# Tidying of a two-layer graph network kernel in raw Bass: constants, SBUF view bounds, semaphore declarations, gather helpers and loop step counts

A Trainium2 kernel in raw Bass, reviewed for correctness before it was run.

## The reference

~~~python
import numpy as np
import jax
import jax.numpy as jnp
def _softmax(x, axis=-1):
    return jax.nn.softmax(x, axis=axis)
def _gelu(x):
    return jax.nn.gelu(x, approximate=True)
def _silu(x):
    return jax.nn.silu(x)
def _sigmoid(x):
    return jax.nn.sigmoid(x)
def _layernorm(x, axis=-1, eps=1e-05):
    m = jnp.mean(x, axis=axis, keepdims=True)
    v = jnp.var(x, axis=axis, keepdims=True)
    return (x - m) / jnp.sqrt(v + eps)
def _scatter_add(tgt, idx, src, axis=0):
    return tgt.at[idx].add(src)
def _segment_sum(src, seg, n):
    return jax.ops.segment_sum(src, seg, n)
kernel_name = 'mk_gnn_preln_d2_gnn_r64_707eb5'
def setup_inputs(seed: int=0):
    np.random.seed(seed)
    _w = jnp.asarray
    def _rec_inputs():
        import jax
        import jax.numpy as jnp
        _gk = jax.random.key(seed)
        x = -0.0005121 + 1.001 * jax.random.normal(jax.random.fold_in(_gk, 1), (100000, 32), jnp.float32)
        src = jax.random.randint(jax.random.fold_in(_gk, 2), (50000,), 0, 100000, jnp.int32)
        dst = jnp.minimum((100000 * jax.random.uniform(jax.random.fold_in(_gk, 3), (50000,)) ** 2.0).astype(jnp.int32), 99999)
        _o = jnp.argsort(dst, stable=True)
        src = src[_o]
        dst = dst[_o]
        edge_attr_2 = jax.random.uniform(jax.random.fold_in(_gk, 11), (50000, 2), jnp.float32, 0.0, 1)
        return (x, src, dst, edge_attr_2)
    x, src, dst, edge_attr_2 = _rec_inputs()
    def _L0_gnn_setup():
        import jax, jax.numpy as jnp
        import numpy as np
        N_NODES = 100000
        N_EDGES = 50000
        IN_CH = 32
        OUT_CH = 32
        DIM = 2
        KSIZE = 3
        def _basis(pseudo):
            p = jnp.clip(pseudo, 0.0, 1.0)
            grid = jnp.linspace(0.0, 1.0, KSIZE, dtype=p.dtype)
            dist = jnp.abs(p[:, :, None] - grid[None, None, :])
            b = jnp.maximum(1.0 - dist * (KSIZE - 1), 0.0)
            basis = jnp.einsum('ea,eb->eab', b[:, 0], b[:, 1])
            return basis.reshape(p.shape[0], -1)
        key = jax.random.key(seed)
        k1, k2, k3, k4, k5, k6 = jax.random.split(key, 6)
        x = jax.random.normal(k1, (N_NODES, IN_CH), dtype=jnp.float32)
        pseudo = jax.random.uniform(k2, (N_EDGES, DIM), dtype=jnp.float32)
        weight = jax.random.normal(k3, (KSIZE * KSIZE, IN_CH, OUT_CH), dtype=jnp.float32) / np.sqrt(IN_CH)
        root_w = jax.random.normal(k4, (OUT_CH, IN_CH), dtype=jnp.float32) / np.sqrt(IN_CH)
        root_b = jax.random.normal(k5, (OUT_CH,), dtype=jnp.float32) * 0.01
        edge_index = jax.random.randint(k6, (2, N_EDGES), 0, N_NODES, dtype=jnp.int64)
        return {'x': x, 'pseudo': pseudo, 'weight': weight, 'root_w': root_w, 'root_b': root_b, 'edge_index': edge_index}
    _L0_gnn_all = _L0_gnn_setup()
    _L0_gnn_in = {k: v for k, v in _L0_gnn_all.items() if k in ('weight', 'root_w', 'root_b')}
    del _L0_gnn_all
    def _L1_gnn_setup():
        import jax, jax.numpy as jnp
        import numpy as np
        H, C = (8, 32)
        N, E = (100000, 25000)
        NEG_SLOPE = 0.2
        LN_EPS = 1e-05
        def layer_norm(x, g, b):
            mu = jnp.mean(x, axis=-1, keepdims=True)
            var = jnp.mean((x - mu) ** 2, axis=-1, keepdims=True)
            return (x - mu) * jax.lax.rsqrt(var + LN_EPS) * g + b
        def gat_conv(x, edge_index, W_gat, att_src, att_dst, bias_gat):
            n = x.shape[0]
            loops = jnp.arange(n, dtype=edge_index.dtype)
            ei = jnp.concatenate([edge_index, jnp.stack([loops, loops])], axis=1)
            src, dst = (ei[0], ei[1])
            xp = (x @ W_gat).reshape(n, H, C)
            a_src = jnp.einsum('nhc,hc->nh', xp, att_src)
            a_dst = jnp.einsum('nhc,hc->nh', xp, att_dst)
            alpha = jax.nn.leaky_relu(a_src[src] + a_dst[dst], NEG_SLOPE)
            m = jax.ops.segment_max(alpha, dst, num_segments=n)
            ea = jnp.exp(alpha - m[dst])
            denom = jax.ops.segment_sum(ea, dst, num_segments=n)
            attn = ea / (denom[dst] + 1e-16)
            msg = xp[src] * attn[..., None]
            out = jax.ops.segment_sum(msg, dst, num_segments=n)
            return out.mean(axis=1) + bias_gat
        key = jax.random.key(seed)
        ks = jax.random.split(key, 8)
        x = jax.random.normal(ks[0], (N, C), dtype=jnp.float32)
        edge_index = jax.random.randint(ks[1], (2, E), 0, N, dtype=jnp.int64)
        s = 1.0 / np.sqrt(C)
        W_gat = jax.random.normal(ks[2], (C, H * C), dtype=jnp.float32) * s
        att_src = jax.random.normal(ks[3], (H, C), dtype=jnp.float32) * s
        att_dst = jax.random.normal(ks[4], (H, C), dtype=jnp.float32) * s
        bias_gat = jnp.zeros((C,), jnp.float32)
        w1 = jax.random.normal(ks[5], (C, 128), dtype=jnp.float32) * s
        b1 = jnp.zeros((128,), jnp.float32)
        w2 = jax.random.normal(ks[6], (128, C), dtype=jnp.float32) / np.sqrt(128)
        b2 = jnp.zeros((C,), jnp.float32)
        g1 = jnp.ones((C,), jnp.float32)
        be1 = jnp.zeros((C,), jnp.float32)
        g2 = jnp.ones((C,), jnp.float32)
        be2 = jnp.zeros((C,), jnp.float32)
        return dict(x=x, edge_index=edge_index, W_gat=W_gat, att_src=att_src, att_dst=att_dst, bias_gat=bias_gat, w1=w1, b1=b1, w2=w2, b2=b2, g1=g1, be1=be1, g2=g2, be2=be2)
    _L1_gnn_all = _L1_gnn_setup()
    _L1_gnn_in = {k: v for k, v in _L1_gnn_all.items() if k in ('W_gat', 'att_src', 'att_dst', 'bias_gat', 'w1', 'b1', 'w2', 'b2', 'g1', 'be1', 'g2', 'be2')}
    del _L1_gnn_all
    return {'x': x, 'src': src, 'dst': dst, 'edge_attr_2': edge_attr_2, 'L0_gnn_weight': _L0_gnn_in['weight'], 'L0_gnn_root_w': _L0_gnn_in['root_w'], 'L0_gnn_root_b': _L0_gnn_in['root_b'], 'L1_gnn_W_gat': _L1_gnn_in['W_gat'], 'L1_gnn_att_src': _L1_gnn_in['att_src'], 'L1_gnn_att_dst': _L1_gnn_in['att_dst'], 'L1_gnn_bias_gat': _L1_gnn_in['bias_gat'], 'L1_gnn_w1': _L1_gnn_in['w1'], 'L1_gnn_b1': _L1_gnn_in['b1'], 'L1_gnn_w2': _L1_gnn_in['w2'], 'L1_gnn_b2': _L1_gnn_in['b2'], 'L1_gnn_g1': _L1_gnn_in['g1'], 'L1_gnn_be1': _L1_gnn_in['be1'], 'L1_gnn_g2': _L1_gnn_in['g2'], 'L1_gnn_be2': _L1_gnn_in['be2']}
def reference(x, src, dst, edge_attr_2, L0_gnn_weight, L0_gnn_root_w, L0_gnn_root_b, L1_gnn_W_gat, L1_gnn_att_src, L1_gnn_att_dst, L1_gnn_bias_gat, L1_gnn_w1, L1_gnn_b1, L1_gnn_w2, L1_gnn_b2, L1_gnn_g1, L1_gnn_be1, L1_gnn_g2, L1_gnn_be2):
    import jax
    import jax.numpy as jnp
    def _L0_gnn_ref(x, pseudo, weight, root_w, root_b, edge_index):
        import jax, jax.numpy as jnp
        import numpy as np
        N_NODES = 100000
        N_EDGES = 50000
        IN_CH = 32
        OUT_CH = 32
        DIM = 2
        KSIZE = 3
        def _basis(pseudo):
            p = jnp.clip(pseudo, 0.0, 1.0)
            grid = jnp.linspace(0.0, 1.0, KSIZE, dtype=p.dtype)
            dist = jnp.abs(p[:, :, None] - grid[None, None, :])
            b = jnp.maximum(1.0 - dist * (KSIZE - 1), 0.0)
            basis = jnp.einsum('ea,eb->eab', b[:, 0], b[:, 1])
            return basis.reshape(p.shape[0], -1)
        row, col = (edge_index[0], edge_index[1])
        basis = _basis(pseudo)
        messages = jnp.einsum('ek,ei,kio->eo', basis, x[row], weight)
        out = jnp.zeros((x.shape[0], weight.shape[2]), dtype=x.dtype).at[col].add(messages)
        degree = jnp.zeros((x.shape[0],), dtype=x.dtype).at[col].add(jnp.ones_like(col, dtype=x.dtype))
        out = out / jnp.maximum(degree, 1.0)[:, None]
        out = out + x @ root_w.T + root_b
        return out
    def _L1_gnn_ref(x, edge_index, W_gat, att_src, att_dst, bias_gat, w1, b1, w2, b2, g1, be1, g2, be2):
        import jax, jax.numpy as jnp
        import numpy as np
        H, C = (8, 32)
        N, E = (100000, 25000)
        NEG_SLOPE = 0.2
        LN_EPS = 1e-05
        def layer_norm(x, g, b):
            mu = jnp.mean(x, axis=-1, keepdims=True)
            var = jnp.mean((x - mu) ** 2, axis=-1, keepdims=True)
            return (x - mu) * jax.lax.rsqrt(var + LN_EPS) * g + b
        def gat_conv(x, edge_index, W_gat, att_src, att_dst, bias_gat):
            n = x.shape[0]
            loops = jnp.arange(n, dtype=edge_index.dtype)
            ei = jnp.concatenate([edge_index, jnp.stack([loops, loops])], axis=1)
            src, dst = (ei[0], ei[1])
            xp = (x @ W_gat).reshape(n, H, C)
            a_src = jnp.einsum('nhc,hc->nh', xp, att_src)
            a_dst = jnp.einsum('nhc,hc->nh', xp, att_dst)
            alpha = jax.nn.leaky_relu(a_src[src] + a_dst[dst], NEG_SLOPE)
            m = jax.ops.segment_max(alpha, dst, num_segments=n)
            ea = jnp.exp(alpha - m[dst])
            denom = jax.ops.segment_sum(ea, dst, num_segments=n)
            attn = ea / (denom[dst] + 1e-16)
            msg = xp[src] * attn[..., None]
            out = jax.ops.segment_sum(msg, dst, num_segments=n)
            return out.mean(axis=1) + bias_gat
        h = gat_conv(x, edge_index, W_gat, att_src, att_dst, bias_gat)
        h = layer_norm(h + x, g1, be1)
        ff = jax.nn.relu(h @ w1 + b1) @ w2 + b2
        return layer_norm(ff + h, g2, be2)
    edge_index = jnp.stack([src, dst])
    h = jnp.maximum(_layernorm(x, axis=-1), 0.0)
    x = x + _L0_gnn_ref(h, edge_attr_2, L0_gnn_weight, L0_gnn_root_w, L0_gnn_root_b, edge_index)
    h = jnp.maximum(_layernorm(x, axis=-1), 0.0)
    x = x + _L1_gnn_ref(h, edge_index, L1_gnn_W_gat, L1_gnn_att_src, L1_gnn_att_dst, L1_gnn_bias_gat, L1_gnn_w1, L1_gnn_b1, L1_gnn_w2, L1_gnn_b2, L1_gnn_g1, L1_gnn_be1, L1_gnn_g2, L1_gnn_be2)
    return x
_drawn_inputs = setup_inputs
def setup_inputs(seed=0):
    import zlib
    import numpy as np
    out = dict(_drawn_inputs(seed))
    spreads = {'L1_gnn_bias_gat': (0.0, 0.1),
     'L1_gnn_b1': (0.0, 0.375),
     'L1_gnn_b2': (0.0, 0.1),
     'L1_gnn_g1': (1.0, 0.2),
     'L1_gnn_be1': (0.0, 0.1),
     'L1_gnn_g2': (1.0, 0.2),
     'L1_gnn_be2': (0.0, 0.1)}
    factors = {'L0_gnn_root_b': 6.909, 'L1_gnn_att_src': 3.348, 'L1_gnn_att_dst': 8.0}
    for name, (base, spread) in spreads.items():
        noise = np.random.default_rng([zlib.crc32(name.encode()), seed]).standard_normal(out[name].shape)
        drawn = base * np.exp(spread * noise) if base else spread * noise
        out[name] = jnp.asarray(drawn.astype(out[name].dtype))
    for name, factor in factors.items():
        out[name] = (out[name] * factor).astype(out[name].dtype)
    return out
~~~

## The kernel before

This version passed the check below.

Parts that the change does not touch are left out, as marked.

~~~python
import concourse.bass as bass
from concourse import mybir
from concourse.alu_op_type import AluOpType as ALU
from contextlib import ExitStack
F32 = mybir.dt.float32
I32 = mybir.dt.int32
ACT = mybir.ActivationFunctionType
AX = mybir.AxisListType
N, E, F, H, HID, KS = 100000, 50000, 32, 8, 128, 9
P = 125
TN = N // P
NB, NJ, CE = 5, 5, 16
SE = NJ * CE
TE = NB * SE
NC = NB * NJ
CN = TN // NC
W = CE * F
G = CE // 4
GF = 4 * F
WT = G * P
EPS = 1e-5
SLOPE = 0.2
DMAS = 16 * CE
N_BOOT = 6 * 4 + 2 + 2 + 2 + 3
UNITS = {"C": 4, "B": 3, "D": 3}
FIRST = {"C": 0, "B": 20, "D": 35}
OUT_DONE = [NB * 32 + 16 * NB * sum(j < n for n in UNITS.values()) for j in range(NJ)]
CREDIT = 4
class Uses:
    def __init__(self, depth=1):
        self.depth, self.base, self.n = depth, 0, 0
    def next(self):
        self.at = self.base + self.n
        self.room = self.at + CREDIT - min(self.n, self.depth - 1)
        bank = self.n % self.depth
        self.n += 1
        return self.at, bank
    def loop(self, b, per):
        self.first = self.base + self.n
        self.base, self.n = self.first + b * per, 0
    def end(self, times, per):
        assert self.n == per, (self.n, per)
        self.base, self.n = self.first + times * per, 0
    def restart(self):
        self.base, self.n = self.base + self.n, 0
DIFF_T = (0, 3, 0, 3, 0)
NORMED = (2, 0)
HE = (0, 3, 4, 0, 3)
def waves(name, before):
    out = []
    for w in range(NJ if name else 2):
        wave = {}
        for part, lag in (("n3", 2), ("n2", 1), ("n1", 0), ("e2", 1), ("e1", 0)):
            back = w < lag
            phase, j = (before, w - lag + NJ) if back else (name, w - lag)
            if phase and (phase != "C" if part[0] == "e" else j < UNITS[phase]):
                wave[part] = (phase, j, back)
        out.append(wave)
    return out
PER = {name: dict(t=3 * n + (name != "C") * NJ * (3 if name == "B" else 2), c=3 * n + (name != "C") * NJ * 2, f=4 * n,
                  n=3 * n + (name != "C") * NJ, steps=4 * n + {"C": 2 * NJ, "B": 3 * NJ, "D": 3 * NJ + 1}[name])
       for name, n in UNITS.items()}
LOADED = [NB * 16 * (1 + sum(j < n for n in UNITS.values())) for j in range(NJ)]
def gnn_program(nc, x, src, dst, edge_attr, w0, root_w, root_b, w_gat, att_src, att_dst, bias_gat,
                w1, b1, w2, b2, g1, be1, g2, be2, out):
    x1_table = nc.dram_tensor("x1_table", [N + E, F], F32, kind="Internal").ap()
    x1_plain = nc.dram_tensor("x1_plain", [P, TN * F], F32, kind="Internal").ap()
    x1_dst = nc.dram_tensor("x1_dst", [NC, P, W], F32, kind="Internal").ap()
    base_dst = nc.dram_tensor("base_dst", [NC, P, W], F32, kind="Internal").ap()
    x_rows = x.rearrange("(p t) f -> p (t f)", p=P)
    x1_rows = x1_table[0:N, :].rearrange("(p t) f -> p (t f)", p=P)
    spare_rows = x1_table[N:N + E, :].rearrange("(c p s) f -> c p (s f)", c=NC, p=P)
    out_rows = out.rearrange("(p t) f -> p (t f)", p=P)
    edge_slots = lambda a: a.rearrange("(b p s) -> p b s", b=NB, p=P)
    with ExitStack() as ctx:
        sb = lambda name, shape, dt=F32: ctx.enter_context(nc.sbuf_tensor(name, shape, dt))
        ps = lambda name: ctx.enter_context(nc.psum_tensor(name, [128, 512], F32))
        sem = lambda name: ctx.enter_context(nc.semaphore(name))
        region1 = sb("region1", [128, TE * F])
        region2 = sb("region2", [128, TE * F])
        msgs = region1
        beta = region1[:, 0:H * TE]
        self_logit = region1[:, H * TE:2 * H * TE]
        denom = region1[:, 2 * H * TE:3 * H * TE]
        masked = region1[:, 3 * H * TE:4 * H * TE]
        weighted = region1[:, 3 * H * TE:3 * H * TE + 2048]
        basis = region2[:, 0:TE * KS]
        products = region2[:, TE * KS:TE * KS + 2 * KS * GF]
        w0_bd = region2[:, 5904:5904 + KS * GF]
        attr = region1[:, 0:800]
        hats = region1[:, 800:3200]
        row_f = region1[0:33, 3200:3200 + 2 * NB * P]
        row_s = region1[0:1, 4500:4500 + 2 * NB * P]
        whole = region1[0:33, 5800:5800 + NB * P]
        row_i = region1[0:1, 6500:6500 + 2 * NB * P].bitcast(I32)
        dst_i = region1[:, 7800:7800 + TE].bitcast(I32)
        dst_f = region1[:, 8200:8200 + TE]
        att = region1[:, 8600:8600 + 2 * H * F].rearrange("p (k c) -> p k c", k=2)
        gat = region1[:, 9200:9200 + H * F]
        diff = region2
        ring = sb("ring", [128, NJ, W])
        index = sb("index", [128, NJ, CE], I32)
        index_out = sb("index_out", [128, NJ, CE], I32)
        nodes = sb("nodes", [128, NJ, 2 * W])
        xT = sb("xT", [128, 3, WT]); hT = sb("hT", [128, 5, WT])
        sq = sb("sq", [128, 4, W]); hrow = sb("hrow", [128, 4, W])
        var = sb("var", [128, 4, CE]); std = sb("std", [128, 4, CE]); rstd = sb("rstd", [128, 4, CE])
        hid = sb("hid", [128, 4, WT])
        stage = sb("stage", [128, W])
        ident = sb("ident", [128, 128]); ident_bias = sb("ident_bias", [128, 128]); center = sb("center", [128, GF])
        root_bd = sb("root_bd", [128, GF])
        gat_bd = sb("gat_bd", [128, H * GF])
        base_bd = sb("base_bd", [128, GF])
        att_vec = sb("att_vec", [128, 2 * H])
        att_bd = sb("att_bd", [128, 4, 2 * H]); src_bd = sb("src_bd", [128, 4, H])
# ... lines 116 to 119 left out
        g2_b = sb("g2_b", [128, F]); be2_b = sb("be2_b", [128, F])
        cont = sb("cont", [128, TE]); cont_next = sb("cont_next", [128, TE])
        head = sb("head", [128, TE]); tail = sb("tail", [128, TE])
        degree = sb("degree", [128, TE])
        scatter_to = sb("scatter_to", [128, TE], I32)
        row_cont = sb("row_cont", [33, NB * P]); row_pass = sb("row_pass", [33, NB * P])
        row_pass_back = sb("row_pass_back", [33, NB * P])
        tails = sb("tails", [128, NB * (F + 1)]); tails_row = sb("tails_row", [33, 1 + P])
        carry_in = sb("carry_in", [33, P]); carry_row = sb("carry_row", [128, P]); carry_last = sb("carry_last", [33, 1])
        carry = sb("carry", [128, NB * (F + 1)])
        next_i = sb("next_i", [128, NB], I32)
        rows = hid[:, :, :].rearrange("p t w -> p (t w)")
        a_tails, a_in, a_carry = rows[0:F + 1, 0:1 + NB * P], rows[0:F + 1, 640:640 + NB * P], rows[0:F + 1, 1280:1280 + NB * P]
        flat = nodes[0:H, :, :].rearrange("p j w -> p (j w)")
        s_ends, s_in, s_carry = flat[:, 0:1 + 2 * NB * P], (flat[:, 1280:1280 + NB * P], flat[:, 1920:1920 + NB * P]), \
            (flat[:, 2560:2560 + NB * P], flat[:, 3200:3200 + NB * P])
        T = [ps(f"T{i}") for i in range(2)]
        C = [ps(f"C{i}") for i in range(2)]
        V = [ps(f"V{i}") for i in range(4)]
        VE = [V[0], V[1], C[1], T[1]]
        edges_in = sem("edges_in"); ends_in = sem("ends_in")
        boot_dma = sem("boot_dma"); boot_pool = sem("boot_pool"); boot_dve = sem("boot_dve")
        boot_pe = sem("boot_pe"); boot_act = sem("boot_act")
        ring_dma = [sem(f"ring_dma{j}") for j in range(NJ)]
        index_in = [sem(f"index_in{j}") for j in range(NJ)]
        ring_used = sem("ring_used")
        ring_saved = [sem(f"ring_saved{j}") for j in range(NJ)]
        ring_filled = sem("ring_filled")
        nodes_in = [sem(f"nodes_in{j}") for j in range(NJ)]
        nodes_ready = sem("nodes_ready")
        rows_kept = sem("rows_kept")
        base_ready = sem("base_ready")
        rows_used = sem("rows_used")
        nodes_out = [sem(f"nodes_out{j}") for j in range(NJ)]
        spare_zero = sem("spare_zero")
        t_ready = sem("t_ready"); t_done = sem("t_done")
        c_ready = sem("c_ready"); c_done = sem("c_done")
        v_ready = sem("v_ready"); v_done = sem("v_done")
        f_ready = sem("f_ready"); f_done = sem("f_done")
        sq_ready = sem("sq_ready"); var_ready = sem("var_ready"); std_ready = sem("std_ready")
        dve_step = sem("dve_step")
        tails_ready = sem("tails_ready"); carry_ready = sem("carry_ready")
        exp_ready = sem("exp_ready")
        cleared = sem("cleared")
        exp_in = sem("exp_in")
        softmax_done = sem("softmax_done")
        sum_ready = sem("sum_ready")
        row_ready = sem("row_ready")
        stage_ready = sem("stage_ready"); msgs_done = sem("msgs_done")
        block = ctx.enter_context(nc.Block())
        unit = lambda t, k: t[0:P, k, :]
        BOOT = 0
        @block.sync
        def _(sp):
            n = [0]
            def load(to, frm, done=None, **kw):
                sp.dma_start(to, frm, **kw).then_inc(done or boot_dma, 16)
                n[0] += done is None
            def index_load(of, b, j, done):
                if done is not None:
                    sp.wait_ge(ring_dma[j], done)
                rows = of.rearrange("(b p j s) -> b p j s", b=NB, p=P, j=NJ)
                sp.dma_start(index[0:P, j, :], rows[b, :, j, :] if isinstance(b, int) else rows[bass.ds(b, 1), :, j, :]).then_inc(index_in[j], 16)
            for j in range(NJ):
                index_load(src, 0, j, None)
            load(dst_i[0:P, :].rearrange("p (b s) -> p b s", b=NB), edge_slots(dst), edges_in)
            load(attr[0:P, :].rearrange("p (b s) -> p b s", b=NB), edge_attr.rearrange("(b p s) a -> p b (s a)", b=NB, p=P), edges_in)
            for j in range(NJ):
                sp.dma_start(nodes[0:P, j, :], x_rows[:, j * 2 * W:(j + 1) * 2 * W]).then_inc(nodes_in[j], 16)
            sp.wait_ge(boot_dve, 1)
# ... lines 190 to 196 left out
            for t in range(4):
                q = slice(t * F, (t + 1) * F)
                load(w0_bd[q, :].rearrange("f (k t o) -> f k t o", k=KS, t=4)[:, :, t, :], w0.rearrange("k f o -> f k o"))
                load(root_bd[q, q], root_w)
                load(gat[q, :], w_gat)
# ... lines 202 to 278 left out
            for name in "CBD":
                for w, wave in enumerate(waves(name, before)):
                    wave_moves(name, 0, w, wave)
                with sp.Fori(0, NB - 2) as b:
                    for w, wave in enumerate(waves(name, name)):
                        wave_moves(name, b + 1, w, wave)
# ... lines 285 to 296 left out
            for j in range(NJ):
                e_load(j, j)
            with sp.Fori(0, NB - 1) as b:
                for j in range(NJ):
                    sp.wait_ge(rows_used, b * NJ + j + 1)
                    e_load((b + 1) * NJ + j, j)
            for j in range(NJ):
                sp.wait_ge(ring_dma[j], 5 * NB * DMAS)
        @block.gpsimd
        def _(pool):
            pool.memset(ident[:, :], 0.0).then_inc(boot_pe, 1)
            pool.memset(w0_bd[:, :], 0.0).then_inc(boot_pool, 1)
            pool.memset(root_bd[:, :], 0.0).then_inc(boot_pool, 1)
            pool.memset(w1_q[:, :, :], 0.0).then_inc(boot_pool, 1)
            pool.wait_ge(boot_pe, 1)
            pool.affine_select(out=ident[:, :], in_=ident[:, :], compare_op=ALU.not_equal, fill=1.0, base=0,
                               pattern=[[-1, 128]], channel_multiplier=1).then_inc(boot_pool, 1)
            pool.wait_ge(boot_pool, 4)
            pool.affine_select(out=ident_bias[:, :], in_=ident[:, :], compare_op=ALU.is_gt, fill=1.0, base=P,
                               pattern=[[0, 128]], channel_multiplier=-1).then_inc(boot_pool, 1)
            pool.iota(scatter_to[:, :], pattern=[[P * SE, NB], [1, SE]], base=N, channel_multiplier=SE).then_inc(boot_pool, 1)
            def gather(table, rows, j):
                pool.sem_inc(cleared, 1)
                for s in range(CE):
                    pool.indirect_dma_start(
                        out=ring[0:P, j, s * F:(s + 1) * F], out_offset=None, in_=table[:, :],
                        in_offset=bass.IndirectOffsetOnAxis(ap=index[0:P, j, s:s + 1], axis=0)).then_inc(ring_dma[j], 16)
            def gather_phase(table, rows, phase, used, saved=False):
                with pool.Fori(0, NB) as b:
                    for j in range(NJ):
                        pool.wait_ge(index_in[j], 16 * NB * phase + 16 * (b + 1))
                        pool.wait_ge(ring_used, NC * used + b * NJ + j + 1)
                        gather(table, rows, j)
            gather_phase(x, N, 0, 0)
            for j in range(NJ):
                pool.wait_ge(nodes_out[j], NB * 32)
            pool.wait_ge(spare_zero, NC * 16)
            with pool.Fori(0, NB) as b:
                for j in range(NJ):
                    pool.wait_ge(ring_filled, b * NJ + j + 1)
                    pool.sem_inc(cleared, 1)
                    for s in range(CE):
                        pool.indirect_dma_start(
                            out=x1_table[:, :], out_offset=bass.IndirectOffsetOnAxis(ap=index_out[0:P, j, s:s + 1], axis=0),
                            in_=ring[0:P, j, s * F:(s + 1) * F], in_offset=None, compute_op=ALU.add).then_inc(ring_dma[j], 16)
            for j in range(NJ):
                pool.wait_ge(ring_dma[j], 2 * NB * DMAS)
            def b_block(b):
                for j in range(NJ):
                    pool.wait_ge(index_in[j], 16 * NB + 16 * (b + 1))
                    pool.wait_ge(ring_used, NC + b * NJ + j + 1)
                    if not isinstance(b, int):
                        pool.wait_ge(ring_saved[j], 32 * b)
                    gather(x1_table, N + E, j)
            b_block(0)
            with pool.Fori(1, NB) as b:
                b_block(b)
            with pool.Fori(0, NB) as b:
                for j in range(NJ):
                    pool.wait_ge(index_in[j], 16 * NB * 2 + 16 * (b + 1))
                    pool.wait_ge(ring_used, 2 * NC + b * NJ + j + 1)
                    pool.wait_ge(ring_saved[j], 32 * NB)
                    gather(x1_table, N + E, j)
            for j in range(NJ):
                pool.wait_ge(nodes_out[j], OUT_DONE[j])
            last_row = pool.to_reg(N - 1)
            with pool.Fori(0, NB) as b:
                for j in range(NJ):
                    pool.wait_ge(ring_filled, NC + b * NJ + j + 1)
                    pool.sem_inc(cleared, 1)
                    for s in range(CE):
                        pool.indirect_dma_start(
                            out=out[:, :], out_offset=bass.IndirectOffsetOnAxis(ap=index_out[0:P, j, s:s + 1], axis=0),
                            in_=ring[0:P, j, s * F:(s + 1) * F], in_offset=None,
                            bounds_check=last_row, oob_is_err=False).then_inc(ring_dma[j], 16)
        @block.tensor
        def _(pe):
            tq, cq, vq, fq = Uses(2), Uses(2), Uses(4), Uses(4)
            mm = nc.tensor.matmul
            pe.sem_inc(ring_used, NJ)
            def transpose(rows, then=None):
                at, bank = tq.next()
                pe.wait_ge(t_done, tq.room)
                for g in range(G):
                    i = nc.tensor.transpose(T[bank][:, g * P:(g + 1) * P], rows[:, g * GF:(g + 1) * GF], ident[0:P, 0:P])
                    i.then_inc(t_ready, 1) if g == G - 1 else None
                return at
            def product(cols_T, right, n=GF, bias=None, t_at=None, frees=None):
                at, bank = cq.next()
                pe.wait_ge(c_done, cq.room)
                if t_at is not None:
                    pe.wait_ge(t_done, t_at + 1 + CREDIT)
                if bias is not None:
                    mm(C[bank][0:P, :], ones[:, 0:P], bias_row[:, bias, :], start=True, stop=True, skip_group_check=True)
                for g in range(G):
                    i = mm(C[bank][0:P, g * n:(g + 1) * n], cols_T[:, g * P:(g + 1) * P], right,
                           start=bias is None, stop=True, skip_group_check=True)
                    if g == 0 and frees is not None:
                        i.then_inc(frees, 1)
# ... lines 396 to 399 left out
            for m in range(2):
                for q, (lo, hi) in enumerate(((0, 4 * P), (4 * P, NB * P))):
                    to = V[1][0:33, m * 128:m * 128 + P] if q else V[2 * m][0:33, 0:4 * P]
                    mm(to, ones[0:1, 0:33], row_s[0:1, m * NB * P + lo:m * NB * P + hi],
                       start=True, stop=True).then_inc(boot_pe, 1)
            pe.wait_ge(boot_dma, 16 * N_BOOT)
            nc.tensor.transpose(V[3][:, 256:256 + GF], root_bd[:, :], ident[:, :]).then_inc(boot_pe, 1)
            pe.wait_ge(t_done, CREDIT)
            def hidden(nT, quarters=range(4)):
# ... lines 409 to 412 left out
            def back(nT):
# ... lines 414 to 416 left out
                for g in range(G):
                    mm(C[bank][0:P, g * GF:(g + 1) * GF], nT[:, g * P:(g + 1) * P], center[:, :], start=False, stop=True, skip_group_check=True)
                for t in range(4):
                    pe.wait_ge(f_done, fq.at - 3 + t + 1 + CREDIT)
                    for g in range(G):
                        i = mm(C[bank][0:P, (4 * g + t) * F:(4 * g + t + 1) * F], hid[:, t, g * P:(g + 1) * P], w2_c[:, :],
                               start=False, stop=True, skip_group_check=True)
                i.then_inc(c_ready, 1)
            def to_T(cols_T, right, t_at, bias=None, plus=None):
# ... lines 426 to 435 left out
            def values(j, g, pieces):
                for q in pieces:
                    at, bank = vq.next()
                    pe.wait_ge(v_done, vq.room)
                    mm(V[bank][0:P, 0:3 * GF], hT[:, HE[j], g * P:(g + 1) * P], w0_bd[:, q * 3 * GF:(q + 1) * 3 * GF],
                       start=True, stop=True).then_inc(v_ready, 1)
            st_t, st = {}, {}
            def a_wave(jx, jh, jv, b):
# ... lines 444 to 483 left out
                if jh is not None:
                    st_t["h0"] = h[0]
            def a_block(b, first, last=False):
                for w in range(2 if last else NJ):
                    if first and w == 1:
# ... lines 489 to 504 left out
            for half in (0, 1):
                pe.wait_ge((tails_ready, carry_ready)[half], 1)
                for bb in range(NB):
                    at, bank = tq.next()
# ... lines 509 to 513 left out
            def wave_products(wave, loaded, gathered):
# ... lines 515 to 544 left out
                if "e1" in wave:
                    st["e1"] = product(xT[:, 0, :], center[:, :], t_at=t["e1"], frees=ring_used)
            pe.wait_ge(v_done, 12 * NC + CREDIT)
            loads = [NB * 16] * NJ
            def wave_block(name, before, b):
# ... lines 550 to 572 left out
            for m in (1, 2):
                pe.wait_ge(tails_ready, m + 1)
                for k in range(0, 2 * NB, 4):
                    at, bank = tq.next()
# ... lines 577 to 581 left out
                pe.wait_ge(t_done, tq.room)
                pe.wait_ge(carry_ready, m + 1)
                for i in range(2 * NB):
                    tr = nc.tensor.transpose(T[bank][0:P, i * H:(i + 1) * H], s_carry[i // NB][:, (i % NB) * P:(i % NB + 1) * P], ident[0:H, 0:H])
# ... lines 586 to 590 left out
            def x_rows(j, c):
                pe.wait_ge(stage_ready, c + 1)
                st["x"] = transpose(stage[0:P, :])
            def x_values(j, g):
                if g == 0:
                    pe.wait_ge(t_done, st["x"] + 1 + CREDIT)
                for q in range(2):
                    at, bank = vq.next()
                    pe.wait_ge(v_done, vq.room)
                    mm(VE[bank][0:P, :], hT[:, DIFF_T[j], g * P:(g + 1) * P], gat_bd[:, q * 512:(q + 1) * 512],
                       start=True, stop=True).then_inc(v_ready, 1)
            def e_block(x_block, y_block):
# ... lines 603 to 625 left out
                if x:
                    at, bank = tq.next()
                    pe.wait_ge(t_done, tq.room)
                    pe.wait_ge(tails_ready, 1 + 2 + x_block + 1)
                    nc.tensor.transpose(T[bank][:, 0:P], tails[0:P, 0:128], ident[0:P, 0:P]).then_inc(t_ready, 1)
                if y:
                    back(xT[:, 2, :])
                if x:
                    at, bank = tq.next()
                    pe.wait_ge(t_done, tq.room)
                    pe.wait_ge(carry_ready, 1 + 2 + x_block + 1)
                    nc.tensor.transpose(T[bank][0:P, 0:128], carry_row[:, :], ident[:, :]).then_inc(t_ready, 1)
            e_block(0, None)
# ... lines 639 to 645 left out
        def _(act):
# ... lines 647 to 654 left out
            def square(k, rows=None):
                if rows is None:
                    at, bank = cq.next()
                    act.wait_ge(c_ready, at + 1)
                    rows = C[bank][0:P, :]
                nc.scalar.activation(unit(sq, k), rows, ACT.Square).then_inc(sq_ready, 1)
            def root(k):
                at, _ = nq.next()
                act.wait_ge(var_ready, at + 1)
                nc.scalar.activation(unit(std, k), unit(var, k), ACT.Sqrt, scale=1.0 / F, bias=cols[0:P, 3:4]).then_inc(std_ready, 1)
            def hidden(quarters=range(4)):
                for t in quarters:
# ... lines 667 to 671 left out
            def a_wave(jx, jh):
# ... lines 673 to 681 left out
                if x: root(1); evac(xT[:, 2, :]); square(2)
            def a_block(first, last=False):
                for w in range(2 if last else NJ):
                    a_wave(None if last else w, None if first and w == 0 or last and w == 1 else (w - 1) % NJ)
# ... lines 686 to 745 left out
            def x_stage(c):
                nc.scalar.activation(stage[0:P, :], diff[0:P, bass.ds(c * W, W)], ACT.Copy).then_inc(stage_ready, 1)
            def e_block(x_block, y_block):
                x, y = x_block is not None, y_block is not None
# ... lines 750 to 778 left out
        def _(dve):
            v = nc.vector
            steps = Uses()
            R = NB * P
# ... lines 783 to 841 left out
            v.tensor_copy(scatter_to[0:P, :], spare)
            dve.wait_ge(boot_pe, 5)
            for m in range(2):
                v.tensor_copy(row_f[:, m * NB * P:m * NB * P + 4 * P], V[2 * m][0:33, 0:4 * P])
# ... lines 846 to 851 left out
            dve.wait_ge(boot_dma, 16 * N_BOOT)
            dve.wait_ge(boot_pe, 6)
            step(v.tensor_copy(root_bd[:, :], V[3][:, 256:256 + GF]))
            dve.sem_inc(boot_dve, 2)
            def spread(k):
                at, _ = nq.next()
                dve.wait_ge(sq_ready, at + 1)
                v.tensor_reduce(unit(var, k), slots(unit(sq, k)), AX.X, ALU.add).then_inc(var_ready, 1)
                return at
            def scale_of(k, at):
                dve.wait_ge(std_ready, at + 1)
                step(v.reciprocal(unit(rstd, k), unit(std, k)))
            def bank_ready():
# ... lines 865 to 877 left out
            def scan_block(rows, b):
                here = bass.ds(b * SE, SE)
                feature = rows[0:P, :].rearrange("p (t f) -> p t f", f=F)
                dve.wait_ge(msgs_done, rq.at + 1 + CREDIT)
                for f in range(F):
                    i = v.tensor_tensor_scan(feature[:, here, f], cont[0:P, here], feature[:, here, f], 0.0, ALU.mult, ALU.add)
# ... lines 884 to 918 left out
            def a_wave(x, cv):
                pending = []
                def products_of(g):
                    rq.next()
                    dve.wait_ge(msgs_done, rq.room)
                    for q in range(3):
                        at, bank = vq.next()
# ... lines 926 to 932 left out
                def sum_of():
                    g, at = pending.pop(0)
                    dve.wait_ge(v_done, at + 1 + CREDIT)
                    v.tensor_reduce(msgs[0:P, bass.ds(cv * W + g * GF, GF)],
                                    products[0:P, (g % 2) * KS * GF:(g % 2 + 1) * KS * GF].rearrange("p (k c) -> p c k", k=KS),
                                    AX.X, ALU.add).then_inc(msgs_done, 1)
                back = cv is not None
                if back: products_of(0)
# ... lines 941 to 949 left out
                if back: sum_of()
            def a_block(b, first, last=False):
                for w in range(2 if last else NJ):
                    a_wave(not last, None if first and w < 2 else b * NJ + w - 2)
# ... lines 954 to 970 left out
            v.memset(a_tails[:, 0:1], 0.0)
            v.tensor_copy(tails[0:P, :].rearrange("p (b f) -> p b f", f=F + 1)[:, :, F], by_block(degree)[:, :, SE - 1]).then_inc(tails_ready, 1)
            tq.base += 8 * NC
            for _ in range(NB):
                at, _ = tq.next()
            dve.wait_ge(t_done, at + 1 + CREDIT)
            step(v.tensor_tensor(a_in, a_tails[:, 0:R], row_cont[0:F + 1, :], ALU.mult))
            v.tensor_tensor_scan(a_carry, row_pass[0:F + 1, :], a_in, 0.0, ALU.mult, ALU.add).then_inc(carry_ready, 1)
            for _ in range(NB):
                at, _ = tq.next()
# ... lines 981 to 986 left out
            step(v.reciprocal(degree[0:P, :], degree[0:P, :]))
            def finish_rows(x1_part, to, at, signal, with_be2=False):
                at_c = rows_over_std(3, at)
                if not with_be2:
# ... lines 991 to 1015 left out
            def wave_rows(name, b, w, wave):
# ... lines 1017 to 1033 left out
                if "e2" in wave:
                    phase, j, back = wave["e2"]
                    dve.wait_ge(c_done, st["h"] + 1 + CREDIT)
                    c = (NC if phase != name else b * NJ) + j - (NJ if back else 0)
                    (logits_dst if phase == "B" else logits_src)(c)
                    if phase == "D" and j == NJ - 1:
                        here = bass.ds(b * SE - SE, SE) if name else slice(TE - SE, TE)
                        for h in range(H):
                            i = v.tensor_tensor_scan(heads_of(self_logit)[:, h, here], cont[0:P, here], heads_of(beta)[:, h, here], 0.0, ALU.mult, ALU.max)
                        step(i)
                if "e1" in wave:
                    relu_rows(0, spread(0))
                    st["h"] = cq.at
                    if name == "B":
                        kept = ring[0:P, wave["e1"][1], :]
                        v.tensor_tensor(slots(kept), slots(kept), be2_b[0:P, :].unsqueeze(1).to_broadcast([P, CE, F]), ALU.add).then_inc(rows_kept, 1)
            before = None
            for name in "CBD":
                per = PER[name]
                tq.restart(); cq.restart()
                start = tq.base
                for w, wave in enumerate(waves(name, before)):
                    wave_rows(name, 0, w, wave)
                lag = cq.base + cq.n - st.get("h", 0)
                with dve.Fori(0, NB - 1) as b:
                    cq.loop(b, per["c"]); nq.loop(b, per["n"]); steps.loop(b, per["steps"])
                    st["h"] = cq.base - lag
                    for w, wave in enumerate(waves(name, name)):
                        wave_rows(name, b + 1, w, wave)
                    cq.end(NB - 1, per["c"]); nq.end(NB - 1, per["n"]); steps.end(NB - 1, per["steps"])
                st["h"] = cq.base - lag
                before = name
            for w, wave in enumerate(waves(None, "D")):
                wave_rows(None, None, w, wave)
            tq.base += NB * sum(per["t"] for per in PER.values())
            tq.restart()
            def to_segments(a):
                for h in range(H):
                    own = heads_of(a)[:, h, ::-1]
                    i = v.tensor_tensor_scan(own, cont_next[0:P, ::-1], own, 0.0, ALU.mult, ALU.max)
                step(i)
            def join(a, op):
                ends = tails[0:P, 0:2 * NB * H].rearrange("p (d b h) -> p d h b", d=2, h=H)
                by = lambda x: x[0:P, :].rearrange("p (h b s) -> p h b s", h=H, b=NB)
                v.tensor_copy(ends[:, 0], by(a)[:, :, :, SE - 1])
                v.tensor_copy(ends[:, 1], by(a)[:, :, :, 0]).then_inc(tails_ready, 1)
                for _ in range(0, 2 * NB, 4):
                    at, _ = tq.next()
# ... lines 1082 to 1085 left out
                v.tensor_tensor_scan(s_carry[0], row_pass[0:H, :], s_in[0], 0.0, ALU.mult, op)
                v.tensor_tensor_scan(s_carry[1][:, ::-1], row_pass_back[0:H, ::-1], s_in[1][:, ::-1], 0.0, ALU.mult, op).then_inc(carry_ready, 1)
                at, _ = tq.next()
                dve.wait_ge(t_done, at + 1 + CREDIT)
# ... lines 1090 to 1118 left out
            def x_products(c, g, pending):
                rq.next()
                dve.wait_ge(msgs_done, rq.room)
                for q in range(2):
                    at, bank = vq.next()
# ... lines 1124 to 1130 left out
            def x_sum(c, pending):
                g, at = pending.pop(0)
                dve.wait_ge(v_done, at + 1 + CREDIT)
                v.tensor_reduce(diff[0:P, bass.ds(c * W + g * GF, GF)],
                                weighted[0:P, (g % 2) * H * GF:(g % 2 + 1) * H * GF].rearrange("p (h c) -> p c h", h=H),
                                AX.X, ALU.add).then_inc(msgs_done, 1)
            def e_block(x_block, y_block):
                x, y = x_block is not None, y_block is not None
# ... lines 1139 to 1151 left out
                def y_finish(j):
# ... lines 1153 to 1155 left out
                    finish_rows(nodes[0:P, j, 0:W], ring[0:P, j, :], spreads["ff"], ring_filled, True)
                    dve.wait_ge(ring_filled, NC + c + 1)
                    dve.sem_inc(rows_used, 1)
                for j in range(NJ):
# ... lines 1160 to 1171 left out
                if x:
                    feature = scan_block(diff, x_block)
                    v.tensor_copy(tails[0:P, 0:F].rearrange("p (a f) -> p a f", a=1),
                                  feature[:, bass.ds(x_block * SE + SE - 1, 1), :]).then_inc(tails_ready, 1)
                if y:
                    y_finish(NJ - 2)
                if x:
                    for _ in range(NJ + (NJ if y else 0) + 1):
                        at, _ = tq.next()
                    dve.wait_ge(t_done, at + 1 + CREDIT)
                    step(v.tensor_tensor(carry_in[0:F, :], tails_row[0:F, 0:P], row_cont[0:F, bass.ds(x_block * P, P)], ALU.mult))
                    v.tensor_tensor_scan(carry_row[0:F, :], row_pass[0:F, bass.ds(x_block * P, P)], carry_in[0:F, :], carry_last[0:F, 0:1],
                                         ALU.mult, ALU.add).then_inc(carry_ready, 1)
                    at, _ = tq.next()
                if y:
                    spreads["ff"] = spread(3)
                    y_finish(NJ - 1)
                if x:
                    dve.wait_ge(t_done, at + 1 + CREDIT)
                    v.tensor_copy(tails_row[0:F, 0:1], tails_row[0:F, P:P + 1])
                    step(v.tensor_copy(carry_last[0:F, :], carry_row[0:F, P - 1:P]))
            e_block(0, None)
            tq.restart(); cq.restart(); vq.restart(); rq.restart()
            with dve.Fori(0, NB - 1) as b:
                STEPS = 3 + 5 * NJ
                tq.loop(b, 2 * NJ + 2); cq.loop(b, NJ); vq.loop(b, 8 * NJ); nq.loop(b, 2 * NJ); rq.loop(b, 4 * NJ); steps.loop(b, STEPS)
                e_block(b + 1, b)
                tq.end(NB - 1, 2 * NJ + 2); cq.end(NB - 1, NJ); vq.end(NB - 1, 8 * NJ); nq.end(NB - 1, 2 * NJ); rq.end(NB - 1, 4 * NJ)
                steps.end(NB - 1, STEPS)
            e_block(None, NB - 1)
_INS = ["x", "src", "dst", "edge_attr_2", "L0_gnn_weight", "L0_gnn_root_w", "L0_gnn_root_b", "L1_gnn_W_gat",
        "L1_gnn_att_src", "L1_gnn_att_dst", "L1_gnn_bias_gat", "L1_gnn_w1", "L1_gnn_b1", "L1_gnn_w2", "L1_gnn_b2",
        "L1_gnn_g1", "L1_gnn_be1", "L1_gnn_g2", "L1_gnn_be2"]
def kernel(**inputs):
    import numpy as np
    import concourse.bacc as bacc
    from concourse.bass_utils import run_bass_kernel_spmd
    nc = bacc.Bacc("TRN2", target_bir_lowering=False, num_devices=1)
    arrays, args = {}, []
    for name in _INS:
        a = np.ascontiguousarray(inputs[name])
        arrays[f"in_{name}"] = a
        args.append(nc.dram_tensor(f"in_{name}", a.shape, mybir.dt.from_np(a.dtype), kind="ExternalInput").ap())
    out = nc.dram_tensor("out_rows", (N, F), F32, kind="ExternalOutput").ap()
    gnn_program(nc, *args, out)
    r = run_bass_kernel_spmd(nc, [arrays], core_ids=[0])
    return r.results[0]["out_rows"]
~~~

## The change

The change cleans up a working kernel without altering the program it emits. It drops names and parameters that nothing needs, and folds the one-use `gather_phase` helper into the loop that gathers `x`. It also writes the bounds of `w0_bd` in terms of `TE`, `KS` and `GF` instead of a bare number. Every semaphore count, buffer placement and loop trip is meant to stay as before.

~~~diff
--- before.py
+++ after.py
@@ -12,9 +12,8 @@
 NB, NJ, CE = 5, 5, 16
 SE = NJ * CE
 TE = NB * SE
 NC = NB * NJ
-CN = TN // NC
 W = CE * F
 G = CE // 4
 GF = 4 * F
 WT = G * P
@@ -85,9 +84,9 @@
         masked = region1[:, 3 * H * TE:4 * H * TE]
         weighted = region1[:, 3 * H * TE:3 * H * TE + 2048]
         basis = region2[:, 0:TE * KS]
         products = region2[:, TE * KS:TE * KS + 2 * KS * GF]
-        w0_bd = region2[:, 5904:5904 + KS * GF]
+        w0_bd = region2[:, TE * KS + 2 * KS * GF:TE * KS + 3 * KS * GF]
         attr = region1[:, 0:800]
         hats = region1[:, 800:3200]
         row_f = region1[0:33, 3200:3200 + 2 * NB * P]
         row_s = region1[0:1, 4500:4500 + 2 * NB * P]
@@ -138,9 +137,9 @@
         V = [ps(f"V{i}") for i in range(4)]
         VE = [V[0], V[1], C[1], T[1]]
         edges_in = sem("edges_in"); ends_in = sem("ends_in")
         boot_dma = sem("boot_dma"); boot_pool = sem("boot_pool"); boot_dve = sem("boot_dve")
-        boot_pe = sem("boot_pe"); boot_act = sem("boot_act")
+        boot_pe = sem("boot_pe")
         ring_dma = [sem(f"ring_dma{j}") for j in range(NJ)]
         index_in = [sem(f"index_in{j}") for j in range(NJ)]
         ring_used = sem("ring_used")
         ring_saved = [sem(f"ring_saved{j}") for j in range(NJ)]
@@ -155,21 +154,23 @@
         t_ready = sem("t_ready"); t_done = sem("t_done")
         c_ready = sem("c_ready"); c_done = sem("c_done")
         v_ready = sem("v_ready"); v_done = sem("v_done")
         f_ready = sem("f_ready"); f_done = sem("f_done")
-        sq_ready = sem("sq_ready"); var_ready = sem("var_ready"); std_ready = sem("std_ready")
+        sq_ready = sem("sq_ready"); std_ready = sem("std_ready")
+        var_ready = sem("var_ready")
         dve_step = sem("dve_step")
-        tails_ready = sem("tails_ready"); carry_ready = sem("carry_ready")
+        tails_ready = sem("tails_ready")
+        carry_ready = sem("carry_ready")
         exp_ready = sem("exp_ready")
         cleared = sem("cleared")
         exp_in = sem("exp_in")
         softmax_done = sem("softmax_done")
         sum_ready = sem("sum_ready")
         row_ready = sem("row_ready")
-        stage_ready = sem("stage_ready"); msgs_done = sem("msgs_done")
+        stage_ready = sem("stage_ready")
+        msgs_done = sem("msgs_done")
         block = ctx.enter_context(nc.Block())
         unit = lambda t, k: t[0:P, k, :]
-        BOOT = 0
         @block.sync
         def _(sp):
             n = [0]
             def load(to, frm, done=None, **kw):
@@ -314,21 +315,19 @@
             pool.wait_ge(boot_pool, 4)
             pool.affine_select(out=ident_bias[:, :], in_=ident[:, :], compare_op=ALU.is_gt, fill=1.0, base=P,
                                pattern=[[0, 128]], channel_multiplier=-1).then_inc(boot_pool, 1)
             pool.iota(scatter_to[:, :], pattern=[[P * SE, NB], [1, SE]], base=N, channel_multiplier=SE).then_inc(boot_pool, 1)
-            def gather(table, rows, j):
+            def gather(table, j):
                 pool.sem_inc(cleared, 1)
                 for s in range(CE):
                     pool.indirect_dma_start(
                         out=ring[0:P, j, s * F:(s + 1) * F], out_offset=None, in_=table[:, :],
                         in_offset=bass.IndirectOffsetOnAxis(ap=index[0:P, j, s:s + 1], axis=0)).then_inc(ring_dma[j], 16)
-            def gather_phase(table, rows, phase, used, saved=False):
-                with pool.Fori(0, NB) as b:
-                    for j in range(NJ):
-                        pool.wait_ge(index_in[j], 16 * NB * phase + 16 * (b + 1))
-                        pool.wait_ge(ring_used, NC * used + b * NJ + j + 1)
-                        gather(table, rows, j)
-            gather_phase(x, N, 0, 0)
+            with pool.Fori(0, NB) as b:
+                for j in range(NJ):
+                    pool.wait_ge(index_in[j], 16 * (b + 1))
+                    pool.wait_ge(ring_used, b * NJ + j + 1)
+                    gather(x, j)
             for j in range(NJ):
                 pool.wait_ge(nodes_out[j], NB * 32)
             pool.wait_ge(spare_zero, NC * 16)
             with pool.Fori(0, NB) as b:
@@ -346,18 +345,18 @@
                     pool.wait_ge(index_in[j], 16 * NB + 16 * (b + 1))
                     pool.wait_ge(ring_used, NC + b * NJ + j + 1)
                     if not isinstance(b, int):
                         pool.wait_ge(ring_saved[j], 32 * b)
-                    gather(x1_table, N + E, j)
+                    gather(x1_table, j)
             b_block(0)
             with pool.Fori(1, NB) as b:
                 b_block(b)
             with pool.Fori(0, NB) as b:
                 for j in range(NJ):
                     pool.wait_ge(index_in[j], 16 * NB * 2 + 16 * (b + 1))
                     pool.wait_ge(ring_used, 2 * NC + b * NJ + j + 1)
                     pool.wait_ge(ring_saved[j], 32 * NB)
-                    gather(x1_table, N + E, j)
+                    gather(x1_table, j)
             for j in range(NJ):
                 pool.wait_ge(nodes_out[j], OUT_DONE[j])
             last_row = pool.to_reg(N - 1)
             with pool.Fori(0, NB) as b:
@@ -373,9 +372,9 @@
         def _(pe):
             tq, cq, vq, fq = Uses(2), Uses(2), Uses(4), Uses(4)
             mm = nc.tensor.matmul
             pe.sem_inc(ring_used, NJ)
-            def transpose(rows, then=None):
+            def transpose(rows):
                 at, bank = tq.next()
                 pe.wait_ge(t_done, tq.room)
                 for g in range(G):
                     i = nc.tensor.transpose(T[bank][:, g * P:(g + 1) * P], rows[:, g * GF:(g + 1) * GF], ident[0:P, 0:P])
@@ -1050,9 +1049,8 @@
             before = None
             for name in "CBD":
                 per = PER[name]
                 tq.restart(); cq.restart()
-                start = tq.base
                 for w, wave in enumerate(waves(name, before)):
                     wave_rows(name, 0, w, wave)
                 lag = cq.base + cq.n - st.get("h", 0)
                 with dve.Fori(0, NB - 1) as b:
@@ -1192,13 +1190,13 @@
                     step(v.tensor_copy(carry_last[0:F, :], carry_row[0:F, P - 1:P]))
             e_block(0, None)
             tq.restart(); cq.restart(); vq.restart(); rq.restart()
             with dve.Fori(0, NB - 1) as b:
-                STEPS = 3 + 5 * NJ
-                tq.loop(b, 2 * NJ + 2); cq.loop(b, NJ); vq.loop(b, 8 * NJ); nq.loop(b, 2 * NJ); rq.loop(b, 4 * NJ); steps.loop(b, STEPS)
+                tq.loop(b, 2 * NJ + 2); cq.loop(b, NJ); vq.loop(b, 8 * NJ); nq.loop(b, 2 * NJ); rq.loop(b, 4 * NJ)
+                steps.loop(b, 3 + 5 * NJ)
                 e_block(b + 1, b)
                 tq.end(NB - 1, 2 * NJ + 2); cq.end(NB - 1, NJ); vq.end(NB - 1, 8 * NJ); nq.end(NB - 1, 2 * NJ); rq.end(NB - 1, 4 * NJ)
-                steps.end(NB - 1, STEPS)
+                steps.end(NB - 1, 3 + 5 * NJ)
             e_block(None, NB - 1)
 _INS = ["x", "src", "dst", "edge_attr_2", "L0_gnn_weight", "L0_gnn_root_w", "L0_gnn_root_b", "L1_gnn_W_gat",
         "L1_gnn_att_src", "L1_gnn_att_dst", "L1_gnn_bias_gat", "L1_gnn_w1", "L1_gnn_b1", "L1_gnn_w2", "L1_gnn_b2",
         "L1_gnn_g1", "L1_gnn_be1", "L1_gnn_g2", "L1_gnn_be2"]
~~~

## The check

The check is the build for the chip, then a run in the instruction-level simulator with its race detector on. The run must end, and the outputs must be finite and agree with the reference within bounds. The ways it can end:

A. it passes
B. a data race: two accesses to the same memory (SBUF, PSUM or DRAM) that nothing orders, a PSUM bank conflict among them
C. a semaphore race: a wait that different increments can meet, or an increment or clear that is not ordered with a wait and can change what the wait sees
D. deadlock or hang: instructions wait on each other for ever, whether the build finds the cycle, the simulator stops, or the run times out
E. NaN or inf turns up in an output or on the way
F. wrong values: finite, but they differ from the reference by more than the check allows
G. a read of memory that was never written or still holds another tile's data, or an access out of bounds
H. the build refuses the kernel: no space, an operand or instruction that the hardware rules do not allow, or a check of the builder such as low-precision accumulation
I. the chip stops the program with an error

## The review, before the run

The earlier version passed. The question is therefore whether any edit changes the emitted instructions or leaves a name undefined.

**`w0_bd` placement.** This is the only edit to an address. `TE = 5 * 80 = 400`, so `TE * KS = 3600`. `GF = 128`, so `2 * KS * GF = 2304` and the start is 5904, as before. The end is `3600 + 3 * 1152 = 7056`, which equals `5904 + 1152`. `products` still ends at 5904, so the two views touch without overlap. `region2` is `TE * F = 12800` columns wide. Safe.

**First gather loop.** The old call was `gather_phase(x, N, 0, 0)`, so both `16 * NB * phase` and `NC * used` were zero.
- The new waits are `16 * (b + 1)` on `index_in[j]` and `b * NJ + j + 1` on `ring_used`, which are the same values.
- On trip 0 the wait is 16, met by the five `index_load(src, 0, j, None)` calls. On trip 4 it is 80. The next phase then starts at `16 * NB + 16 = 96`, so the sequence continues.
- The `ring_used` waits run from 1 to 25. The first five are met by `pe.sem_inc(ring_used, NJ)`. The B phase starts at `NC + 1 = 26`.
- Loop-variable expressions of both forms already serve as wait values elsewhere: `32 * b` on `ring_saved` and `b * NJ + j + 1` on `ring_filled`.

**`gather` signature.** The `rows` argument was never used in the body. The Pool block is shown in full, and its three calls, `gather(x, j)` once and `gather(x1_table, j)` twice, match the new signature. The DMA operands are unchanged, as is the `cleared` increment. Each call still raises `ring_dma[j]` by `16 * CE = 256`. Five passes of five blocks give 6400, which is the final `5 * NB * DMAS`.

**Semaphore declarations.** `var_ready` moves after `std_ready`, `boot_act` goes, and several lines are split. Every other handle is still created once. The count falls from 61 to 60. Handles are referred to by Python name, so renumbering moves no wait to another counter. No visible wait or increment uses `boot_act`; the visible boot handshakes use `boot_pe`, `boot_pool`, `boot_dve` and `boot_dma`.

**VectorE step accounting.** `STEPS` was `3 + 5 * NJ = 28`, and both `steps.loop` and `steps.end` now receive 28 directly. The assertion in `Uses.end` compares the same number. The other `loop` and `end` arguments are unchanged.

**Removed `start = tq.base`.** This is a plain read with no side effect. The loop over `"CBD"` is fully visible and never uses it. The `start=` in `mm(...)` is a keyword argument and is unrelated.

**PSUM banks, buffer reuse, numerics.** No matmul flag, bank choice, credit, wait target, dtype or operand differs. The ring slots are still guarded by the same `ring_used`, `ring_saved` and `ring_dma` waits. No new race, deadlock, stale read or rounding change can arise from these edits.

**Least trusted place.** This is the set of removed names against the parts not shown: `CN`, `BOOT`, `boot_act`, and the `then` parameter of PE's `transpose`. A remaining use would raise a Python error while the kernel is built.
- `CN` would be 32, but the visible layouts use `W`, `2 * W`, `CE` and `G` instead.
- `BOOT` was a constant zero with no visible use.
- `then` is not mentioned in the body of `transpose`, and the visible call, `transpose(stage[0:P, :])`, passes one argument.
- All four look like leftovers, but the omitted lines keep a small doubt open.

Chances: A 95%, B 0.5%, C 0.5%, D 0.7%, E 0.2%, F 0.6%, G 0.3%, H 2%, I 0.2%.

Forecast: A

## The result

The version passed the check.

## Which parts matter

Each of these was run through the same check:

- the change without its part at lines 142 to 161 (from `boot_pe = sem("boot_pe"); boot_act = sem("boot_act")`) of the kernel before: passed the check

## Why

The printed edits leave the emitted work as it was. Both the full change and the change without its part at lines 142 to 161 passed the check.

**`w0_bd` in `region2`.** The start `TE * KS + 2 * KS * GF` is 3600 + 2304 = 5904, and the end `TE * KS + 3 * KS * GF` is 7056. The old slice, `5904:5904 + KS * GF`, had the same bounds. `products` covers 3600 to 5904, so the weights begin where it stops. Both bounds written one `KS * GF` lower would have put the start at 4752, inside `products`. VectorE's products would then share bytes with weights that the PE still reads (not run).

**First gather.** The old call `gather_phase(x, N, 0, 0)` set `phase` and `used` to 0. The inlined waits, `16 * (b + 1)` on `index_in[j]` and `b * NJ + j + 1` on `ring_used`, are those expressions with the zero terms gone. The `ring_used` waits run from 1 to 25, and the first five are covered by `pe.sem_inc(ring_used, NJ)`. The B block begins at `NC + b * NJ + j + 1` = 26. Keeping a stray `NC` in the inlined wait would have made Pool's first wait 26 against an opening credit of 5. Further credit comes from products that use gathered rows, as `frees=ring_used` shows in the visible `e1` product, so a hang would be likely (not run; PE's first phase is left out).

**`gather` without `rows`.** The body never read that parameter. All three calls in the Pool block have the new form. The same 16 copies per call go to the same ring slices, and each raises `ring_dma[j]` by 16. A call left in the old three-argument form would have stopped the build with a Python error (not run).

**Semaphore declarations.** Waits and increments name Python handles, so declaration order gives them no meaning. Dropping `boot_act` lowers the count from 61 to 60. The run without the part at lines 142 to 161 keeps `boot_act` and the old place of `var_ready`, and it passed. With the full version's pass, this shows that neither arrangement matters to the check. A remaining use of `boot_act` in code that the build runs would have raised a Python error in the full version, and its pass rules that out.

**Step counts.** `STEPS` was `3 + 5 * NJ` = 28. `steps.loop` and `steps.end` now receive that expression separately. This is the one edit that makes later drift easier, because two copies must agree. `Uses.end` asserts `self.n == per`, so a wrong number in `end` stops the build. A wrong number in `loop` alone passes that assertion and shifts `base` from the second trip on, so step waits could never pass or could pass too early (not run).

**Other removed names.** `CN`, `BOOT`, `start = tq.base` and the `then` parameter of `transpose` have no visible use. The pass shows that no executed line needs them.

**What stays open.** The two runs do not isolate the `w0_bd`, gather and step edits one by one; those rest on the arithmetic. No comparison of the emitted instructions is shown, so their identity is inferred from the code.

## On a chip

The edits give a chip nothing new to decide. The Trainium skill's page on DMA says that a row repeated within one accumulating scatter keeps only one addend on trn2. The visible `iota` with `base=N` gives each edge slot its own spare row, while the lines that fill `index_out` are left out.

## The review in hindsight

The forecast was right. The deciding step was to replace each edited expression by its number: 5904 and 7056 for `w0_bd`, zero for `phase` and `used`, 28 for the steps. That left removed names as the main exposure. The review placed its least trust there and gave H, the build refusing the kernel, the largest share after A. The pass then settled it, since the build executes the code that would have raised.

One passage is loose. "Each call still raises `ring_dma[j]` by `16 * CE = 256`. Five passes of five blocks give 6400" speaks of `gather` calls, but only three of the five passes are gathers. The other two are the scatter into `x1_table` and the scatter into `out`, whose own loops add the same 256 per slot in each block. The total of 6400 is correct.

The review also did not say that `steps.loop`, unlike `steps.end`, has no assertion behind its number.

## What to carry to other kernels

In a clean-up, replace every rewritten constant, slice and wait value by its number before and after, and check that neighbouring views of one buffer still meet without overlap. When a parameterised helper is folded into one caller, put the old arguments into each wait and check that the next phase's first wait follows on from the last. Check that no executed line uses a removed name; here the passing build showed that none of the executed lines left out raised an error over one. When a shared constant is split into copies, see which copies an assertion guards.
